# A change to a kernel

A Trainium2 kernel in raw Bass. Each change is traced through the code before it is run; then its result is given, and at the end why.

## The inputs

From the reference program:

~~~python
kernel_name = 'mk_gnn_resnorm_d4_gnn_r8_561e7b'
~~~

The reference program's inputs, by name, type and shape:

~~~text
x: float32 [12500, 16]
src: int32 [412500]
dst: int32 [412500]
edge_attr_16: float32 [412500, 16]
edge_type_8: int32 [412500]
L0_gnn_edge_emb: float32 [8, 256]
L0_gnn_w_ih: float32 [48, 16]
L0_gnn_w_hh: float32 [48, 16]
L0_gnn_b_ih: float32 [48]
L0_gnn_b_hh: float32 [48]
L1_gnn_We: float32 [16, 256]
L1_gnn_be: float32 [256]
L1_gnn_bias: float32 [16]
L2_gnn_W1: float32 [8, 16, 16]
L2_gnn_root1: float32 [16, 16]
L2_gnn_b1: float32 [16]
L2_gnn_W2: float32 [8, 16, 16]
L2_gnn_root2: float32 [16, 16]
L2_gnn_b2: float32 [16]
L3_gnn_W1: float32 [64, 32]
L3_gnn_b1: float32 [64]
L3_gnn_W2: float32 [16, 64]
L3_gnn_b2: float32 [16]
~~~

## The kernel

This version passes the check below. Parts that the changes do not touch are left out, as marked.

~~~python
from contextlib import ExitStack, contextmanager
import concourse.bass as bass
# ... lines 3 to 9 stand in the diff
P = 128
N_NODES = 12500
N_EDGES = 412500
D = 16
TYPES = 8
# ... lines 15 to 19 left out
LOAD_GROUPS = -(-REAL_TILES // P)
TILES = LOAD_GROUPS * P
# ... lines 22 to 24 left out
Q = 4
QUADS = -(-BLOCKS // Q)
C = 5
SPARE = 3
FIFTH = 3277
RING = 8
ATTR_TILES = TILES
GROUP = 320
GROUPS = N_NODES // GROUP
SELF = GROUPS
NT = GROUPS + 1
BATCH = 10
BATCHES = NT // BATCH
SPREAD = 3
HOTS = GROUPS * SPREAD + 1
SLOTS = QUADS * P * NT
TRASH = SLOTS + TILES * P
RW = D + 5
ST_SEL = HOTS * P
ST_KIND = ST_SEL + NT * P
ST_CODE = ST_KIND + NT * 8
ST_SELT = ST_CODE + NT * 4
# ... lines 47 to 54 left out
AW = D + 1
# ... lines 56 to 61 left out
def memory(nc, ctx):
    m = type("Memory", (), {})()
    m.dma_sem = lambda name: ctx.enter_context(nc.semaphore(name))
    sb = lambda name, shape, dt=F32: ctx.enter_context(nc.sbuf_tensor(name, shape, dt))
# ... lines 66 to 70 left out
    m.ident = sb("ident", [P, P])
    m.ident_b = sb("ident_b", [P, P], BF16)
    m.ident_h = sb("ident_h", [P, P], F16)
# ... lines 74 to 77 left out
    m.iota = sb("iota", [P, P])
    m.iota_b = sb("iota_b", [P, P], BF16)
    m.first = sb("first", [P, BLOCKS])
    m.minus_first = sb("minus_first", [P, BLOCKS + 1])
    m.node = sb("node", [P, BLOCKS])
    m.code_of = sb("code_of", [P, SPREAD])
# ... lines 84 to 86 left out
    m.steps = sb("steps", [1, BLOCKS + 3], I32)
    m.last = sb("last", [1, BLOCKS], I32)
# ... lines 89 to 108 left out
    sb = lambda name, shape, dt=F32: ctx.enter_context(nc.sbuf_tensor(name, shape, dt))
# ... lines 110 to 115 left out
def stage_semaphores(nc, prefix):
    with ExitStack() as ctx:
        used = []
        def sem(name):
            used.append(ctx.enter_context(nc.semaphore(f"{prefix}_{name}")))
# ... lines 121 to 127 left out
def load_and_constants(nc, m, e, a, tables, rec, spills):
    with ExitStack() as ctx:
        sb = lambda name, shape, dt=F32: ctx.enter_context(nc.sbuf_tensor(name, shape, dt))
        pb = lambda name, shape: ctx.enter_context(nc.psum_tensor(name, shape, F32))
# ... lines 132 to 142 left out
        has = sb("has", [P, BLOCKS, LOAD_GROUPS])
# ... lines 144 to 163 left out
        rows_ready, cols_in_psum, cols_taken, w0_in_psum, ends_ready, ends_in_psum, span_ready, span_in_psum = (
            sem(n) for n in ("rows_ready", "cols_in_psum", "cols_taken", "w0_in_psum", "ends_ready", "ends_in_psum",
                             "span_ready", "span_in_psum"))
        dve_step = sem("dve_step0")
        n_w = [0]
        with nc.Block() as block:
# ... lines 170 to 301 left out
            def _(dve):
                v = nc.vector
                count = [0]
                def link(ins):
                    count[0] += 1
                    ins.then_inc(dve_step, 1)
                    dve.wait_ge(dve_step, count[0])
# ... lines 309 to 322 left out
                with dve.Fori(0, LOAD_GROUPS) as j:
# ... lines 324 to 326 left out
                    last.then_inc(rows_ready, 1)
# ... lines 328 to 382 left out
                dve.wait_ge(cols_taken, LOAD_GROUPS)
# ... lines 384 to 397 left out
                link(v.tensor_scalar(fa[:, :], ib, -1.0, float(SELF), ALU.mult, ALU.add))
                link(v.tensor_tensor(ia, ia, e.key[:, :], ALU.mult))
                link(v.tensor_tensor(ic, ic, ia, ALU.add))
                link(v.tensor_scalar(e.fields[:, :, 0], ic, 1.0, None, ALU.add))
                link(v.tensor_tensor(fa[:, :], fa[:, :], e.key[:, :], ALU.mult))
                link(v.tensor_tensor(fa[:, :], fa[:, :], ib, ALU.add))
                link(v.tensor_copy(ia, e.fields[:, :, 1]))
                link(v.tensor_scalar(ia, ia, 7, None, ALU.logical_shift_right))
                link(v.tensor_scalar(e.key[:, :], ia, float(P * NT), None, ALU.mult))
                link(v.tensor_tensor(e.key[:, :], e.key[:, :], fa[:, :], ALU.add))
                link(v.tensor_scalar(fa[:, :], e.fields[:, :, 1], float(N_NODES), NOWHERE, ALU.is_ge, ALU.mult))
                link(v.tensor_tensor(e.key[:, :], e.key[:, :], fa[:, :], ALU.add))
# ... lines 410 to 416 stand in the diff
        sem = ctx.enter_context(stage_semaphores(nc, "sort"))
        ring = sb("ring", [P, RING, Q, C, RW])
        idx = sb("idx", [P, RING, Q, C], I32)
# ... lines 420 to 426 left out
        before = sb("before", [P, Q, C, NT])
        rank, off, inside, here, slot, away, part, whole, over = (
            sb(n, [P, Q, C]) for n in ("rank", "off", "inside", "here", "slot", "away", "part", "whole", "over"))
        late_wide = sb("late", [P, Q * (C + 1)], BF16)
        late_of = late_wide.rearrange("p (q c) -> p q c", q=Q)
        late = late_of[:, :, 0:C]
        late_base = sb("late_base", [P, Q])
# ... lines 434 to 442 stand in the diff
        spill_sum = [sb(f"spill_sum{k}", [1, Q]) for k in range(2)]
        zero_rec = sb("zero_rec", [P, RW])
        ends_room = m.own48.rearrange("p b k f -> p (b k f)").bitcast(F8)
# ... lines 446 to 450 left out
        HALF = Q // 2
        ps_count = pb("ps_count", [P, 2, 2, 512])
        ps_sums = ps_count[:, :, :, 0:HALF * (C + 1) * NT].rearrange("p a w (q c g) -> p a w q c g", q=HALF, c=C + 1)
# ... lines 454 to 459 stand in the diff
        ps_rows = pb("ps_rows", [P, 2, 4, P])
        ps_hist = pb("ps_hist", [P, 512])
# ... lines 462 to 480 stand in the diff
            return i0, i1
        def first_tiles(eng, n):
            return [eng.value_load(m.quad_tile0[0:1, bass.ds(n, 1), q:q + 1].squeeze(1), min_val=0, max_val=REAL_TILES - 1)
                    for q in range(Q)]
        def all_steps(eng):
            i0 = eng.value_load(m.quad_steps[0:1, QUADS:QUADS + 1], min_val=1, max_val=1 << 20)
            i1 = eng.value_load(m.quad_steps[0:1, QUADS + 1:QUADS + 2], min_val=RING, max_val=1 << 20)
            return i0, i1
        def tiles(at, n):
            return bass.ds(nc.s_assert_within(at, 0, TILES - n, skip_runtime_bounds_check_because=BOUNDED), n)
        def local(i, i0):
            return nc.s_assert_within(i - i0, 0, TILES // C, skip_runtime_bounds_check_because=BOUNDED) & LOCAL
        def place_of(i):
# ... lines 494 to 503 stand in the diff
                    with sp.Fori(i0, i1) as i:
                        sp.wait_ge(attr_in, i * (16 * Q))
                        sp.sem_inc(sp_passed, 1)
                        sp.wait_ge(scattered, i + 1)
# ... lines 508 to 514 stand in the diff
                    sp.wait_ge(built, b + 1)
                    sp.sem_inc(sp_passed, 1)
# ... lines 517 to 522 stand in the diff
                    sp.wait_ge(rows_taken, b * GROUPS_ALL + GROUPS_ALL + 2)
                    sp.sem_inc(sp_passed, 1)
                    sp.wait_ge(stored, b * 32 + 64)
                    sp.sem_inc(sp_passed, 1)
                    sp.dma_start(stream[bass.ds(b, 1), :, :].squeeze(0), made[:, h, 0:ST_CODE // 2]).then_inc(stored, 16)
                    sp.dma_start(tail[bass.ds(b, 1), :, :].squeeze(0), made[:, h, ST_CODE // 2:]).then_inc(stored, 16)
                def move_blocks(n, blocks):
                    _, i1 = quad_range(sp, n)
                    sp.wait_ge(scattered, i1 + RING)
                    sp.sem_inc(sp_passed, 1)
# ... lines 533 to 538 stand in the diff
                sp.sem_inc(stored, 64)
                sp.wait_ge(ring_made, READY)
                load_attrs(0)
                with sp.Fori(0, QUADS - 1) as n:
                    load_attrs(n + 1)
                    move_blocks(n, Q)
                i0, i1 = all_steps(sp)
                with sp.Fori(i0, i1) as i:
                    sp.wait_ge(attr_in, i * (16 * Q))
                    sp.sem_inc(sp_passed, 1)
# ... lines 549 to 555 stand in the diff
                    n = sp.value_load(m.spill[0:1, Q + 1 + q:Q + 2 + q], min_val=0, max_val=TILES * P)
                    at = nc.s_assert_within(n + SLOTS, 0, TRASH, skip_runtime_bounds_check_because=BOUNDED)
                    sp.dma_start(rec[q][bass.ds(at, P), :], zero_rec[:, :]).then_inc(wiped, 16)
                sp.wait_ge(wiped, 16 * Q)
                sp.wait_ge(stored, (BLOCKS + 2) * 32)
            @block.gpsimd
            def _(pool):
                _, end = all_steps(pool)
                with pool.Fori(0, end, RING) as u:
                    for s in range(RING):
                        pool.wait_ge(fields_ready, u + s + 1)
                        pool.sem_inc(passed, 1)
                        pool.wait_ge(attr_in, u * (16 * Q) + (s + 1) * (16 * Q))
# ... lines 569 to 571 left out
                        for c in range(C):
# ... lines 573 to 578 left out
                            for q in range(Q):
                                nc.gpsimd.indirect_dma_start(
                                    out=rec[q], out_offset=bass.IndirectOffsetOnAxis(ap=idx[:, s, q, c:c + 1], axis=0),
                                    in_=ring[:, s, q, c, :], in_offset=None).then_inc(landed[at & 1], 16)
# ... lines 583 to 587 left out
            def _(act):
                act.sem_inc(scattered, RING - 1)
                act.wait_ge(ring_made, READY)
# ... lines 591 to 595 left out
                def prepare(n):
                    i0, i1 = quad_range(act, n)
                    t0 = first_tiles(act, n)
                    act.wait_ge(scattered, i0 + 1)
                    if not isinstance(n, int):
                        act.wait_ge(hot_made, i0 + n)
                    make_keys(n, i0, 0, t0)
                    with act.Fori(i0, i1) as i:
                        for q in range(Q):
                            now = tiles(t0[q] + local(i, i0) * C, C)
                            last = nc.scalar.copy(ring[:, place_of(i), q, :, D + 1:D + 5].squeeze(1), e.fields[:, now, :])
                        last.then_inc(fields_ready, 1)
                        act.wait_ge(scattered, i + 2)
                        make_keys(n, i + 1, local(i + 1, i0) * C, t0)
                def pads():
                    i0, i1 = all_steps(act)
                    with act.Fori(i0, i1) as i:
# ... lines 613 to 635 stand in the diff
                    for q in range(Q):
                        take_rows(n * Q + q, q & 1)
                pads()
                for b in range((QUADS - 1) * Q, BLOCKS):
                    take_rows(b, b & 1)
            @block.tensor
            def _(pe):
                mm = nc.tensor.matmul
                def count(a):
                    now = bass.ds(a & 1, 1)
                    pe.wait_ge(hot_made, a + 1)
                    pe.wait_ge(taken, a + 1)
                    for w in range(2):
                        mm(ps_count[:, now, w, 0:HALF * (C + 1) * NT].squeeze(1), m.upper_b[:, :],
                           hot_all[:, now, w, :].squeeze(1), start=True, stop=False, skip_group_check=True)
                        for d in range(1, C + 1):
                            last = mm(ps_sums[:, now, w, :, d:C + 1, :].squeeze(1), m.ones_b[:, :],
                                      hots_of[:, now, w, :, 0:C + 1 - d, :].squeeze(1), start=False, stop=d == C,
                                      skip_group_check=True)
                    last.then_inc(counted, 1)
                def count_late(i):
                    pe.wait_ge(late_made, i + 1)
                    mm(ps_late_all[:, 0:Q * (C + 1)], m.upper_b[:, :], late_wide[:, :], start=True, stop=False, skip_group_check=True)
                    for d in range(1, C + 1):
                        last = mm(ps_late_sums[:, :, d:C + 1], m.ones_b[:, :], late_of[:, :, 0:C + 1 - d], start=False,
                                  stop=d == C, skip_group_check=True)
                    last.then_inc(late_counted, 1)
                def one_quad(n):
                    i0, i1 = quad_range(pe, n)
                    count(i0 + n)
                    with pe.Fori(i0, i1) as i:
                        count(i + n + 1)
# ... lines 668 to 697 stand in the diff
                    for q in range(Q):
                        turn(n * Q + q, q & 1)
                        count_sources(n * Q + q, q & 1)
                for b in range((QUADS - 1) * Q, BLOCKS):
                    turn(b, b & 1)
                    count_sources(b, b & 1)
                mm(hist, m.zeros[:, 0:P], m.zeros[:, 0:BLOCKS], start=False, stop=True, skip_group_check=True)\
                    .then_inc(hist_done, 1)
            @block.vector
            def _(dve):
# ... lines 708 to 710 left out
                v.memset(ring[:, :, :, :, :], 1.0).then_inc(ring_made, 1)
                v.memset(late_base[:, :], float(SLOTS)).then_inc(ring_made, 1)
                v.memset(zero_rec[:, :], 0.0).then_inc(ring_made, 1)
                for c in range(C):
                    spare = SPARE - 1 if c == C - 1 else c & 1
                    for made_of in (trash, none):
                        v.tensor_scalar(made_of[:, :, c], m.trash_row[:, :].to_broadcast([P, Q]), float(spare * P), None,
                                        ALU.add).then_inc(ring_made, 1)
                v.tensor_scalar(row_first[:, :], m.first[:, 0:QUADS], float(NT), None, ALU.mult).then_inc(ring_made, 1)
# ... lines 720 to 725 stand in the diff
                dve.sem_inc(rows_taken, 2)
                dve.sem_inc(built, 2)
                def find(i, n):
                    a = i + n
                    now = bass.ds(a & 1, 1)
# ... lines 731 to 733 left out
                    v.tensor_tensor(hots_of[:, now, :, :, 0:C, :].squeeze(1).rearrange("p w q c g -> p (w q) c g"),
                                    keys[:, place_of(i), :, :].squeeze(1).unsqueeze(3).to_broadcast(shape),
                                    row[:, :].unsqueeze(1).unsqueeze(1).to_broadcast(shape), ALU.is_equal).then_inc(hot_made, 1)
                def place(i, n):
                    a = i + n
                    now = bass.ds(a & 1, 1)
                    my_keys = keys[:, place_of(i), :, :].squeeze(1)
                    done = [0]
                    def made_one(ins):
                        done[0] += 1
                        ins.then_inc(step, 1)
# ... lines 745 to 755 left out
                    v.tensor_tensor(base[:, :, :].rearrange("p (w q) g -> p w q g", w=2),
                                    base[:, :, :].rearrange("p (w q) g -> p w q g", w=2),
                                    ps_total[:, now, :, :, :].squeeze(1), ALU.add).then_inc(taken, 1)
# ... lines 759 to 769 left out
                    v.tensor_scalar(late[:, :, :], rank[:, :, :], float(P), None, ALU.is_ge).then_inc(late_made, 1)
# ... lines 771 to 793 left out
                def one_quad(n):
                    i0, i1 = quad_range(dve, n)
                    dve.wait_ge(idx_ready, i0)
# ... lines 797 to 805 left out
                def split_sources(b, h):
                    dve.wait_ge(sources_taken, b + 1)
                    dve.wait_ge(ends_summed, b + 1)
                    dve.sem_inc(dve_passed, 1)
                    for k, (out, w) in enumerate(((hi1, BLOCKS), (lo1, P))):
                        shape = [P, SORT_SHARE, w]
                        last = v.tensor_tensor(out[h], sources[:, h, k, :].unsqueeze(2).to_broadcast(shape),
                                               m.iota[:, 0:w].unsqueeze(1).to_broadcast(shape), ALU.is_equal, saturate=False)
                    last.then_inc(ends_made, 1)
                def build(b, h):
                    now = hots(h)
                    mine = bass.ds(b * SORT_SHARE + ATTR_SHARE * BLOCKS, SORT_SHARE)
# ... lines 818 to 852 stand in the diff
                    one_quad(n + 1)
                    for q in range(Q):
                        build(n * Q + q, q & 1)
                i0, i1 = all_steps(dve)
                with dve.Fori(i0, i1) as i:
                    dve.wait_ge(scattered, i + 1)
                    v.tensor_copy(idx[:, place_of(i), :, :].squeeze(1), none[:, :, :])\
# ... lines 860 to 862 left out
                v.tensor_scalar(spill_f[:, :], late_base[0:1, :], float(P - 1 - SLOTS), float(P), ALU.add, ALU.max)\
# ... lines 864 to 880 left out
                dve.wait_ge(hist_done, 1)
                v.tensor_tensor(m.deg[:, :], m.deg[:, :], hist, ALU.add)
def spill_pass(nc, m, name, rec, table, sums, wide, by_attr):
    cols = wide * D + (0 if by_attr else TYPES)
    with ExitStack() as ctx:
        sb = lambda n, shape, dt=F32: ctx.enter_context(nc.sbuf_tensor(f"{name}_{n}", shape, dt))
        pb = lambda n, shape: ctx.enter_context(nc.psum_tensor(f"{name}_{n}", shape, F32))
        sem = ctx.enter_context(stage_semaphores(nc, name))
# ... lines 889 to 900 left out
        src_ready, turned, same_made, outer_made, sums_ready, place_made, out_ready, step, passed = (
            sem(n) for n in ("src_ready", "turned", "same_made", "outer_made", "sums_ready", "place_made", "out_ready",
                             "step", "passed"))
        rec_in, landed, added = (m.dma_sem(f"{name}_{n}") for n in ("rec_in", "landed", "added"))
        def count(eng):
# ... lines 906 to 908 left out
        with nc.Block() as block:
            @block.sync
            def _(sp):
                n = count(sp)
                for q in range(Q):
                    with sp.Fori(n[q], n[q + 1]) as i:
# ... lines 915 to 917 left out
                        sp.dma_start(recs[:, :], rec[q][bass.ds(at, P), :]).then_inc(rec_in, 16)
# ... lines 919 to 935 left out
            def _(pe):
                n = total(pe)
                with pe.Fori(0, n) as i:
                    pe.wait_ge(rec_in, i * 16 + 16)
# ... lines 940 to 945 left out
            def _(act):
                n = total(act)
                with act.Fori(0, n) as i:
# ... lines 949 to 952 left out
                    nc.scalar.copy(out_rows[:, :], summed[:, :]).then_inc(out_ready, 1)
            @block.vector
            def _(dve):
# ... lines 956 to 959 left out
                with dve.Fori(0, n) as i:
                    dve.wait_ge(rec_in, i * 16 + 16)
                    v.tensor_copy(src[:, :], recs[:, D + 4:D + 5]).then_inc(src_ready, 1)
                    if not by_attr:
                        v.tensor_scalar(outer[:, cols - TYPES:cols], m.iota[:, 1:1 + TYPES], recs[:, D + 3:D + 4], None,
                                        ALU.is_equal).then_inc(step, 1)
# ... lines 966 to 983 left out
def kind_pass(nc, m, name, stream, spilled, layer, by_count=None, count=False, weights=(), width=D):
    cols = TYPES * 3 * D
    cols_all = cols + (TYPES if count else 0)
    sums_w = TYPES * D
    with ExitStack() as ctx:
        sb = lambda n, shape, dt=F32: ctx.enter_context(nc.sbuf_tensor(f"{name}_{n}", shape, dt))
        pb = lambda n, shape: ctx.enter_context(nc.psum_tensor(f"{name}_{n}", shape, F32))
# ... lines 991 to 1015 left out
        def hots(tile):
            return tile[:, :].bitcast(F8)
        with nc.Block() as block:
# ... lines 1019 to 1063 left out
            def _(pe):
                mm = nc.tensor.matmul
                def gather(b, q, h):
                    now = hots(hot[q])
# ... lines 1068 to 1072 left out
                    for n in range(BATCH):
                        j = q * BATCH + n
                        spread = SPREAD if j < GROUPS else 1
                        for k in range(spread):
                            at = n * SPREAD + k
                            rows = m.own48[:, (5 * j >> 1) + k, :, :] if j < GROUPS else own_rows[:, h, :, :]
                            last = mm(got[q & 1][:, n * 3 * D:(n + 1) * 3 * D], now[:, at * P:(at + 1) * P],
                                      rows, start=k == 0, stop=k == spread - 1)
                    last.then_inc(gathered, 1)
                def scatter(b, q, h):
                    now = hots(sel[q])
# ... lines 1084 to 1203 left out
def attr_pass(nc, m, name, stream, rec, spilled, weights):
    cols = AW * D
    share = ATTR_SHARE
    first_tile = 0
    with ExitStack() as ctx:
        sb = lambda n, shape, dt=F32: ctx.enter_context(nc.sbuf_tensor(f"{name}_{n}", shape, dt))
        pb = lambda n, shape: ctx.enter_context(nc.psum_tensor(f"{name}_{n}", shape, F32))
        sem = ctx.enter_context(stage_semaphores(nc, name))
        st = [sb(f"st{h}", [P, ST_SEL // 2], BF16) for h in range(2)]
        recb = [sb(f"recb{h}", [P, NT, RW]) for h in range(2)]
# ... lines 1214 to 1237 left out
        def hots(h):
            return st[h][:, :].bitcast(F8)
        with nc.Block() as block:
# ... lines 1241 to 1264 left out
            def _(pool):
                g = nc.gpsimd
                with nc.Fori(0, BLOCKS, 2, engines=[pool.engine], hint_back_edge=True) as pair:
                    b = nc.s_assert_within(pair, 0, BLOCKS - 2, skip_runtime_bounds_check_because=EVEN)
                    for h in range(2):
                        now = bass.ds((b + h) * share + first_tile, share)
# ... lines 1271 to 1416 left out
def split_pass(nc, m, name, first=False):
# ... lines 1418 to 1420 left out
        step = sem("step")
# ... lines 1422 to 1438 left out
        sb = lambda n, shape, dt=F32: ctx.enter_context(nc.sbuf_tensor(f"{name}_{n}", shape, dt))
        sem = ctx.enter_context(stage_semaphores(nc, name))
        tmp = [sb(f"tmp{n}", [P, BLOCKS, D]) for n in range(4)]
        one = [sb(f"one{n}", [P, BLOCKS]) for n in range(2)]
        step, to_act, from_act, x_ready = (sem(n) for n in ("step", "to_act", "from_act", "x_ready"))
# ... lines 1444 to 1450 left out
                def link(ins):
                    count[0] += 1
                    ins.then_inc(step, 1)
                    dve.wait_ge(step, count[0])
# ... lines 1455 to 1482 left out
def relu_pass(nc, m, table_out):
    h_ready, h_out = m.dma_sem("h_ready"), m.dma_sem("h_out")
    with nc.sbuf_tensor("h_keep", [P, BLOCKS, D], F32) as keep, nc.Block() as block:
# ... lines 1486 to 1499 left out
        step, to_act, from_act = (sem(n) for n in ("step", "to_act", "from_act"))
# ... lines 1501 to 1525 left out
def spill_sheaf_pass(nc, m, rec, table, sums):
    with ExitStack() as ctx:
        sb = lambda n, shape, dt=F32: ctx.enter_context(nc.sbuf_tensor(f"x4_{n}", shape, dt))
        pb = lambda n, shape: ctx.enter_context(nc.psum_tensor(f"x4_{n}", shape, F32))
# ... lines 1530 to 1555 left out
        rows = pb("rows", [P, 4, P])
# ... lines 1557 to 1561 left out
        rec_in, landed, added = (m.dma_sem(f"x4_{n}") for n in ("rec_in", "landed", "added"))
# ... lines 1563 to 1637 left out
                    def link(ins):
                        done[0] += 1
                        ins.then_inc(step, 1)
                        dve.wait_ge(step, i * LINKS + done[0])
# ... lines 1642 to 1680 left out
def slot_sheaf_pass(nc, m, stream, tail):
    K3 = 3 * (D + 1)
    BT = 8
    NB = NT // BT
    SUB = 4
    NS = NT // SUB
    SET = (0, 1, 2, 0, 1)
    with ExitStack() as ctx:
        sb = lambda n, shape, dt=F32: ctx.enter_context(nc.sbuf_tensor(f"sheaf_{n}", shape, dt))
        pb = lambda n, shape: ctx.enter_context(nc.psum_tensor(f"sheaf_{n}", shape, F32))
# ... lines 1691 to 1695 left out
        code = [sb(f"code{q}", [P, BT]) for q in range(NB)]
        own = sb("own", [P, BLOCKS + 2, 2 * K3], BF16)
        side = [sb(f"side{w}", [P, 3 * K3], BF16) for w in range(2)]
# ... lines 1699 to 1740 left out
        def hots(tile):
            return tile[:, :].bitcast(F8)
# ... lines 1743 to 1746 left out
        with nc.Block() as block:
# ... lines 1748 to 1861 left out
            def _(pe):
                mm = nc.tensor.matmul
                def turn(s_all, s):
                    q, first = s >> 1, (s & 1) * SUB
                    now, own_side = hots(gather[q]), side[s // (NS // 2)]
# ... lines 1867 to 1871 left out
                    for k in range(SUB):
                        j = s * SUB + k
                        spread = SPREAD if j < GROUPS else 1
                        for c in range(spread):
                            at = (first + k) * SPREAD + c
                            rows = own[:, (5 * j >> 1) + c, :] if j < GROUPS else own_side[:, K3:3 * K3]
# ... lines 1878 to 1893 left out
                def reflect(s_all, s, n):
                    pe.wait_ge(hid_ready, s_all + 1)
                    if not s & 1:
                        pe.wait_ge(v_taken, n)
                        mm(ps_v, m.ones_b[0:3, :], bias8[0:3, :, :].rearrange("p k c -> p (k c)"), start=True, stop=False,
                           skip_group_check=True)
                    for c in range(SUB):
                        at = ((s & 1) * SUB + c) * 2 * D
                        last = mm(ps_v[:, at:at + 2 * D], hid[s & 1][:, c * P:(c + 1) * P], m.w3v[:, :], start=False, stop=True,
                                  skip_group_check=True)
                    last.then_inc(hid_read, 1)
                def scatter(n, q, b):
                    now = hots(sel[q])
                    pe.wait_ge(split_ready, n + 1)
                    pe.wait_ge(hot_ready, n + 1)
                    if q == 0:
                        pe.wait_ge(finished, b + 1)
                        mm(acc_bank[:, 0:6 * D], m.zeros[:, 0:P], m.zeros[:, 0:6 * D], start=True, stop=False,
                           skip_group_check=True)
                    pe.sem_inc(pe_passed, 1)
                    parts, now_t = msg3[SET[q]], hot_t[SET[q]]
                    for c in range(BT):
                        j = q * BT + c
                        mm(acc, now[:, c * P:(c + 1) * P], parts[:, :, c, 0, :], start=False, stop=False,
                           skip_group_check=True)
# ... lines 1919 to 1927 left out
                def all_sums(start):
                    for n, bank in enumerate(by_src + [acc_bank]):
                        for c in range(2):
                            last = mm(bank[:, c * 256:(c + 1) * 256], m.zeros[:, 0:P], m.zeros[:, 0:256], start=start, stop=not start,
                                      skip_group_check=True)
# ... lines 1933 to 1968 left out
            def _(dve):
                v = nc.vector
                made = [0]
                def link(ins):
                    made[0] += 1
                    ins.then_inc(parts_made, 1)
                    dve.wait_ge(parts_made, made[0])
# ... lines 1976 to 1998 left out
                for p in range(3):
                    at = p * (D + 1)
                    for side_at, out in ((0, 0), (K3, D)):
                        cols = m.ident[0:2 * K3, side_at + at:side_at + at + D]
# ... lines 2003 to 2006 left out
                    for side_at, out in ((D, 2 * D), (K3 + D, 2 * D + 1)):
                        cols = m.ident[0:2 * K3, side_at + at:side_at + at + 1]
# ... lines 2009 to 2023 left out
                def compute(n, k):
# ... lines 2025 to 2058 left out
                    v.tensor_tensor(msg[k][:, :, :, :], xx[:, :, :, :], part[:, :, :, :], ALU.subtract).then_inc(msg_ready, 1)
# ... lines 2060 to 2137 left out
def relational_nodes(m):
    def body(v, link, on_act, tmp, one, per_node):
# ... lines 2140 to 2142 left out
        on_act(v.tensor_tensor(z, h, per_node(one[0]), ALU.subtract), ACT.Exp, e, z)
        on_act(v.tensor_reduce(one[0][:, :], e, AX.X, ALU.add), ACT.Ln, one[1][:, :], one[0][:, :])
        link(v.tensor_tensor(z, z, per_node(one[1]), ALU.subtract))
        link(v.tensor_tensor(y, z, m.x3[:, :, 0:D], ALU.add))
    return body
def gnn_kernel(nc, a, out):
    dram = lambda name, shape, dt=F32: nc.dram_tensor(name, shape, dt, kind="Internal").ap()
    tables = [dram(f"table{n}", (NODE_PAD, D)) for n in range(4)]
# ... lines 2151 to 2156 stand in the diff
    with ExitStack() as ctx:
        m = memory(nc, ctx)
# ... lines 2159 to 2167 stand in the diff
        kind_pass(nc, m, "e0", stream, spills[0], 0, count=True, weights=(m.w0a[:, :], m.w0x[:, :]), width=4 * D)
        node_pass(nc, m, "n0", gru_nodes(m), tables[1])
        split_pass(nc, m, "s1")
        spill_pass(nc, m, "x1", rec, tables[1], spills[1], AW, True)
        attr_pass(nc, m, "e1", stream, rec, spills[1], (m.w1a[:, :], m.w1b[:, :], m.w1c[:, :]))
        node_pass(nc, m, "n1", conv_nodes(m), tables[2])
        split_pass(nc, m, "s2")
        spill_pass(nc, m, "x2", rec, tables[2], spills[2], TYPES, False)
        kind_pass(nc, m, "e2", stream, spills[2], 2, by_count=m.icnt, weights=(m.w2a[:, 0, :], m.w2x[:, 0, :]))
# ... lines 2177 to 2185 left out
def kernel(**inputs):
# ... lines 2187 to 2197 left out
    attr = np.asarray(inputs["edge_attr_16"])
# ... lines 2199 to 2208 left out
~~~

## The check

Each version is built for the chip and then run in the instruction-level simulator with its race detector on. The run must end, and the outputs must be finite and agree with the reference within bounds. A version can fail by a data race, a semaphore race, a deadlock, NaN or inf, wrong values, a read of memory that it has not written, or a refusal by the build. The simulator fills memory that was never written with NaN and refuses most reads of bytes that still belong to an earlier tile.

## Change 1, to the kernel above

~~~diff
--- before.py
+++ after.py
@@ -3,7 +3,7 @@
 import concourse.mybir as mybir
 import numpy as np
 F32, I32, BF16 = mybir.dt.float32, mybir.dt.int32, mybir.dt.bfloat16
-F16, F8 = mybir.dt.float16, mybir.dt.float8e4
+F16, F8, I16 = mybir.dt.float16, mybir.dt.float8e4, mybir.dt.int16
 ALU = mybir.AluOpType
 ACT = mybir.ActivationFunctionType
 AX = mybir.AxisListType
@@ -410,7 +410,7 @@
                 link(v.tensor_copy(m.ident_h[:, :], m.ident[:, :]))
                 link(v.tensor_copy(m.upper_b[:, :], m.upper[:, :]))
                 v.memset(m.ones_b[:, :], 1.0)
-def sort_pass(nc, m, e, attr, rec, stream, tail):
+def sort_pass(nc, m, e, attr, rec, lines, stream, tail):
     with ExitStack() as ctx:
         sb = lambda n, shape, dt=F32: ctx.enter_context(nc.sbuf_tensor(f"sort_{n}", shape, dt))
         pb = lambda n, shape: ctx.enter_context(nc.psum_tensor(f"sort_{n}", shape, F32))
@@ -434,9 +434,13 @@
         none = sb("none", [P, Q, C], I32)
         trash = sb("trash", [P, Q, C])
         recb = sb("recb", [P, 2, NT, RW])
-        code = sb("code", [P, 2, 2, NT], F16)
-        rows_code = sb("rows_code", [P, NT, P], F16)
-        rows_dst = sb("rows_dst", [P, NT, P + 2], F16)
+        cols = sb("cols", [P, 2, 2, 3, NT], F16)
+        square = sb("square", [P, 2, NT])
+        cols_t = sb("cols_t", [3 * NT, 2, P], F16)
+        rows = [sb(f"rows{h}", [3, NT, 2, P], F16) for h in range(2)]
+        window = sb("window", [3, SPREAD + 1, P], F16)
+        window_bias = sb("window_bias", [P, SPREAD + 1])
+        line_at = sb("line_at", [3, SPREAD + 3])
         made = sb("made", [P, 2, ST_BYTES // 2], BF16)
         spill_f = sb("spill_f", [1, Q])
         spill_i = sb("spill_i", [1, Q], I32)
@@ -454,6 +458,7 @@
         ps_before = ps_sums[:, :, :, :, 0:C, :]
         ps_total = ps_sums[:, :, :, :, C, :]
         ps_late_all = pb("ps_late", [P, 512])
+        ps_cols = ps_late_all[0:3 * NT, P:3 * P].rearrange("p (w n) -> p w n", w=2)
         ps_late_sums = ps_late_all[:, 0:Q * (C + 1)].rearrange("p (q c) -> p q c", q=Q)
         ps_late = ps_late_sums[:, :, 0:C]
         ps_late_total = ps_late_sums[:, :, C]
@@ -462,19 +467,23 @@
         hist = ps_hist[:, 0:BLOCKS]
         (keys_ready, fields_ready, idx_ready, scattered, hot_made, counted, taken, late_made, late_counted, step,
          rows_ready, rows_taken, codes_made, built, passed, sp_passed, base_made, ring_made, spill_made,
-         dve_passed, pe_passed, act_passed, sel_t_made, codes_used, sources_taken, ends_made, ends_summed, hist_done) = (
+         dve_passed, pe_passed, act_passed, x_made, squares_made, kinds_made, cols_turned, cols_taken, line_made,
+         sources_taken, ends_made, ends_summed, hist_done) = (
             sem(n) for n in (
                 "keys_ready", "fields_ready", "idx_ready", "scattered", "hot_made", "counted", "taken", "late_made",
                 "late_counted", "step", "rows_ready", "rows_taken", "codes_made", "built", "passed", "sp_passed",
                 "base_made", "ring_made", "spill_made", "dve_passed", "pe_passed",
-                "act_passed", "sel_t_made", "codes_used", "sources_taken", "ends_made", "ends_summed", "hist_done"))
+                "act_passed", "x_made", "squares_made", "kinds_made", "cols_turned", "cols_taken", "line_made",
+                "sources_taken", "ends_made", "ends_summed", "hist_done"))
         landed = [m.dma_sem(f"sort_landed{k}") for k in range(2)]
-        attr_in, rec_in, stored, wiped = (m.dma_sem(f"sort_{n}") for n in ("attr_in", "rec_in", "stored", "wiped"))
+        attr_in, rec_in, lines_out, rows_in, stored, wiped = (
+            m.dma_sem(f"sort_{n}") for n in ("attr_in", "rec_in", "lines_out", "rows_in", "stored", "wiped"))
         LINKS = 14
-        READY = 4 + 2 * C + Q
+        READY = 5 + 2 * C + Q
         ROW_GROUPS = NT // 4
-        GROUPS_ALL = 3 * ROW_GROUPS
-        THIRD = GROUPS // 3
+        SEL_T = SPREAD * ROW_GROUPS
+        GROUPS_ALL = SEL_T + ROW_GROUPS
+        MIDDLE = SPREAD * P // 2
         def quad_range(eng, n):
             i0 = eng.value_load(m.quad_steps[0:1, bass.ds(n, 1)], min_val=0, max_val=1 << 20)
             i1 = eng.value_load(m.quad_steps[0:1, bass.ds(n + 1, 1)], min_val=1, max_val=1 << 20)
@@ -494,10 +503,13 @@
             return bass.ds(i & (RING - 1), 1)
         def hots(h):
             return made[:, h, :].bitcast(F8)
+        def tiles_of(n):
+            w, first = n // ROW_GROUPS, 4 * (n % ROW_GROUPS)
+            return w, first, min(4, (GROUPS if 0 < w < SPREAD else NT) - first)
         with nc.Block() as block:
             @block.sync
             def _(sp):
-                rows = attr.rearrange("(t p) f -> p t f", p=P)
+                edges = attr.rearrange("(t p) f -> p t f", p=P)
                 def load_attrs(n):
                     i0, i1 = quad_range(sp, n)
                     t0 = first_tiles(sp, n)
@@ -508,7 +520,7 @@
                         sp.sem_inc(sp_passed, 1)
                         for q in range(Q):
                             sp.dma_start(ring[:, place_of(i), q, :, 0:D].squeeze(1),
-                                         rows[:, tiles(t0[q] + local(i, i0) * C, C), :]).then_inc(attr_in, 16)
+                                         edges[:, tiles(t0[q] + local(i, i0) * C, C), :]).then_inc(attr_in, 16)
                 def load_records(b, n, q):
                     sp.wait_ge(rec_in, b * 16)
                     sp.sem_inc(sp_passed, 1)
@@ -517,6 +529,15 @@
                     sp.dma_start(recb[:, q & 1, :, :],
                                  rec[q][0:SLOTS, :].rearrange("(n p j) f -> n p j f", p=P, j=NT)
                                  [bass.ds(n, 1), :, :, :].squeeze(0)).then_inc(rec_in, 16)
+                def lay_rows(b, h):
+                    sp.wait_ge(cols_taken, b + 1)
+                    sp.sem_inc(sp_passed, 1)
+                    sp.wait_ge(rows_ready, b * GROUPS_ALL + GROUPS_ALL)
+                    sp.sem_inc(sp_passed, 1)
+                    sp.dma_start(lines[h].rearrange("r j w n -> (r j) w n"), cols_t[:, :, :]).then_inc(lines_out, 16)
+                    sp.wait_ge(lines_out, b * 16 + 16)
+                    sp.sem_inc(sp_passed, 1)
+                    sp.dma_start(rows[h][0:3, :, :, :], lines[h]).then_inc(rows_in, 16)
                 def store(b, h):
                     sp.wait_ge(built, b + 1 + 2)
                     sp.sem_inc(sp_passed, 1)
@@ -533,6 +554,7 @@
                     load_records(n * Q, n, 0)
                     load_records(n * Q + 1, n, 1)
                     for q in range(blocks):
+                        lay_rows(n * Q + q, q & 1)
                         store(n * Q + q, q & 1)
                         if q + 2 < blocks:
                             load_records(n * Q + q + 2, n, q + 2)
@@ -549,7 +571,7 @@
                     sp.wait_ge(scattered, i + 1)
                     sp.sem_inc(sp_passed, 1)
                     for q in range(Q):
-                        sp.dma_start(ring[:, place_of(i), q, :, 0:D].squeeze(1), rows[:, 0:C, :]).then_inc(attr_in, 16)
+                        sp.dma_start(ring[:, place_of(i), q, :, 0:D].squeeze(1), edges[:, 0:C, :]).then_inc(attr_in, 16)
                 move_blocks(QUADS - 1, BLOCKS - (QUADS - 1) * Q)
                 sp.wait_ge(spill_made, 1)
                 for q in range(Q):
@@ -613,23 +635,28 @@
                         act.wait_ge(scattered, i + 1)
                         nc.scalar.copy(ring[:, place_of(i), 0, :, D + 1:D + 5].squeeze(1), e.fields[:, 0:C, :]).then_inc(fields_ready, 1)
                 def take_rows(b, h):
+                    act.wait_ge(cols_turned, b + 3)
+                    act.wait_ge(lines_out, b * 16)
+                    nc.scalar.copy(cols_t[:, :, :], ps_cols).then_inc(cols_taken, 1)
+                    act.wait_ge(stored, b * 32 + 32)
+                    act.sem_inc(act_passed, 1)
+                    now = hots(h)
+                    by_window = now[:, 0:GROUPS * SPREAD * P].rearrange("p (j k n) -> p j k n", k=SPREAD, n=P)
                     for n in range(GROUPS_ALL):
-                        at = 4 * (n % ROW_GROUPS)
-                        act.wait_ge(rows_ready, b * GROUPS_ALL + n + 1)
-                        if n < ROW_GROUPS:
-                            if n == 0:
-                                act.wait_ge(sel_t_made, b)
-                            nc.scalar.copy(rows_dst[:, at:at + 4, 0:P], ps_rows[:, n & 1, :, :]).then_inc(rows_taken, 1)
-                        elif n < 2 * ROW_GROUPS:
-                            if n == ROW_GROUPS:
-                                act.wait_ge(codes_used, b)
-                            nc.scalar.copy(rows_code[:, at:at + 4, :], ps_rows[:, n & 1, :, :]).then_inc(rows_taken, 1)
+                        w, first, count = tiles_of(n)
+                        act.wait_ge(rows_ready, b * GROUPS_ALL + (n + 1 + 2 * GROUPS_ALL))
+                        act.sem_inc(act_passed, 1)
+                        if n < SEL_T and first + count == NT:
+                            nc.scalar.activation(now[:, (HOTS - 1) * P:HOTS * P], ps_rows[:, n & 1, count - 1, :], ACT.Relu,
+                                                 bias=window_bias[:, w:w + 1], saturate=False)
+                            count -= 1
+                        if n < SEL_T:
+                            out = by_window[:, first:first + count, w, :]
                         else:
-                            if n == 2 * ROW_GROUPS:
-                                act.wait_ge(stored, b * 32 + 32)
-                            act.sem_inc(act_passed, 1)
-                            nc.scalar.copy(hots(h)[:, ST_SEL + at * P:ST_SEL + (at + 4) * P].rearrange("p (k n) -> p k n", n=P),
-                                           ps_rows[:, n & 1, :, :], saturate=False).then_inc(rows_taken, 1)
+                            at = ST_SELT + first * P
+                            out = now[:, at:at + 4 * P].rearrange("p (k n) -> p k n", n=P)
+                        nc.scalar.activation(out, ps_rows[:, n & 1, 0:count, :], ACT.Relu, bias=window_bias[:, w:w + 1],
+                                             saturate=False).then_inc(rows_taken, 1)
                 prepare(0)
                 with act.Fori(0, QUADS - 1) as n:
                     prepare(n + 1)
@@ -668,30 +695,30 @@
                         count_late(i)
                 def turn(b, h):
                     pe.wait_ge(codes_made, b + 1)
+                    pe.wait_ge(cols_taken, b)
+                    for what in range(2):
+                        last = mm(ps_cols[:, what, :], cols[:, h, what, :, :].rearrange("p r j -> p (r j)"), m.ident_h[:, :],
+                                  start=True, stop=True, skip_group_check=True)
+                    last.then_inc(cols_turned, 1)
+                    pe.wait_ge(rows_in, b * 16 + 16)
+                    pe.sem_inc(pe_passed, 1)
                     for n in range(GROUPS_ALL):
+                        w, first, count = tiles_of(n)
+                        what = int(w >= SPREAD)
                         pe.wait_ge(rows_taken, b * GROUPS_ALL + n + 1)
-                        if n == 2 * ROW_GROUPS:
-                            pe.wait_ge(sel_t_made, b + 1)
-                        if n >= 2 * ROW_GROUPS:
-                            pe.sem_inc(pe_passed, 1)
-                        for k in range(4):
-                            j = 4 * (n % ROW_GROUPS) + k
-                            if n < 2 * ROW_GROUPS:
-                                what = 1 - n // ROW_GROUPS
-                                last = mm(ps_rows[:, n & 1, k, :], code[:, h, what, j:j + 1].to_broadcast([P, P]),
-                                          m.ident_h[:, :], start=True, stop=True)
-                            else:
-                                last = mm(ps_rows[:, n & 1, k, :], hots(h)[:, ST_SELT + j * P:ST_SELT + (j + 1) * P],
-                                          m.ident_b[:, :], start=True, stop=True)
-                        last.then_inc(rows_ready, 1)
+                        mm(ps_rows[:, n & 1, 0:count, :], window[:, w, :], rows[h][:, first:first + count, what, :],
+                           start=True, stop=True).then_inc(rows_ready, 1)
                 def count_sources(b, h):
                     pe.wait_ge(ends_made, b + 1)
                     pe.sem_inc(pe_passed, 1)
                     for n in range(SORT_SHARE):
                         last = mm(hist, lo1[h][:, n, :], hi1[h][:, n, :], start=False, stop=False, skip_group_check=True)
                     last.then_inc(ends_summed, 1)
+                pe.wait_ge(ring_made, READY)
                 mm(hist, m.zeros[:, 0:P], m.zeros[:, 0:BLOCKS], start=True, stop=False, skip_group_check=True)
                 pe.sem_inc(ends_summed, 2)
+                pe.sem_inc(cols_turned, 2)
+                pe.sem_inc(rows_ready, 2 * GROUPS_ALL)
                 one_quad(0)
                 with pe.Fori(0, QUADS - 1) as n:
                     one_quad(n + 1)
@@ -720,6 +747,25 @@
                 for q in range(Q):
                     v.tensor_scalar(key_bias[:, :, q], m.minus_first[:, 0:QUADS], 3.0 * NT, -float(q * P * NT), ALU.mult, ALU.add)\
                         .then_inc(ring_made, 1)
+                laid = [0]
+                def link(ins):
+                    laid[0] += 1
+                    ins.then_inc(line_made, 1)
+                    dve.wait_ge(line_made, laid[0])
+                starts = [1.0 - MIDDLE + w * P for w in range(SPREAD)] + [0.0]
+                for w, start in enumerate(starts):
+                    v.tensor_scalar(line_at[:, w:w + 1], m.ident[0:3, 2:3], 2.0 * start, None, ALU.mult)
+                    link(v.tensor_scalar(window_bias[:, w:w + 1], m.node[:, 0:1], start, None, ALU.add))
+                link(v.tensor_tensor(window_bias[:, :], window_bias[:, :], window_bias[:, :], ALU.mult))
+                v.tensor_scalar(window_bias[:, :], window_bias[:, :], -1.0, 1.0, ALU.mult, ALU.add)
+                v.tensor_scalar(line_at[:, SPREAD + 2:SPREAD + 3], m.ident[0:3, 2:3], 2.0, None, ALU.mult)
+                link(v.tensor_tensor(line_at[:, SPREAD + 1:SPREAD + 2], m.ident[0:3, 0:1], m.ident[0:3, 1:2], ALU.add))
+                link(v.tensor_tensor(line_at[:, 0:SPREAD + 1], line_at[:, 0:SPREAD + 1],
+                                     line_at[:, SPREAD + 1:SPREAD + 2].to_broadcast([3, SPREAD + 1]), ALU.subtract))
+                for w in range(SPREAD + 1):
+                    link(v.tensor_scalar(window[:, w, :], m.iota[0:3, :], line_at[:, SPREAD + 2:SPREAD + 3],
+                                         line_at[:, w:w + 1], ALU.mult, ALU.add))
+                dve.sem_inc(ring_made, 1)
                 dve.wait_ge(ring_made, READY)
                 dve.sem_inc(counted, 2)
                 dve.sem_inc(taken, 2)
@@ -818,35 +864,30 @@
                     v.tensor_copy(sources[:, h, 0, :], m.src_hi[:, mine])
                     v.tensor_copy(sources[:, h, 1, :], m.src_lo[:, mine]).then_inc(sources_taken, 1)
                     dve.wait_ge(rec_in, b * 16 + 16)
-                    v.tensor_copy(code[:, h, 0, :], recb[:, h, :, D + 1:D + 2].squeeze(2))
-                    v.tensor_scalar(code[:, h, 1, :], recb[:, h, :, D + 2:D + 3].squeeze(2), m.minus_first[:, bass.ds(b, 1)],
-                                    None, ALU.add).then_inc(codes_made, 1)
+                    dve.wait_ge(cols_turned, b + 1)
+                    x = cols[:, h, :, 2, :]
+                    v.tensor_scalar(x[:, 0, :], recb[:, h, :, D + 1:D + 2].squeeze(2), -float(MIDDLE), None, ALU.add)
+                    v.tensor_scalar(x[:, 1, :], recb[:, h, :, D + 2:D + 3].squeeze(2), m.minus_first[:, bass.ds(b, 1)], -1.0,
+                                    ALU.add, ALU.max).then_inc(x_made, 1)
+                    dve.wait_ge(x_made, b + 1)
+                    v.tensor_tensor(cols[:, h, :, 0, :], x, x, ALU.mult)
+                    v.tensor_tensor(square[:, :, :], x, x, ALU.mult).then_inc(squares_made, 1)
+                    dve.wait_ge(squares_made, b + 1)
+                    v.tensor_tensor(cols[:, h, :, 1, :], square[:, :, :], cols[:, h, :, 0, :], ALU.subtract).then_inc(codes_made, 1)
                     split_sources(b, h)
                     dve.wait_ge(stored, b * 32 + 32)
                     dve.sem_inc(dve_passed, 1)
                     v.tensor_copy(made[:, h, ST_CODE // 2:ST_SELT // 2].bitcast(F32), recb[:, h, :, D + 1:D + 2].squeeze(2))
                     v.tensor_tensor(now[:, ST_KIND:ST_CODE].rearrange("p (j t) -> p j t", t=TYPES),
                                     m.iota[:, 1:1 + TYPES].unsqueeze(1).to_broadcast([P, NT, TYPES]),
-                                    recb[:, h, :, D + 3:D + 4].to_broadcast([P, NT, TYPES]), ALU.is_equal, saturate=False)
-                    dve.wait_ge(rows_taken, b * GROUPS_ALL + ROW_GROUPS + 2)
-                    dve.sem_inc(dve_passed, 1)
-                    sel_t = now[:, ST_SELT:ST_SELT + NT * P].rearrange("p (j n) -> p j n", n=P)
-                    for js in (slice(0, NT - 1), slice(NT - 1, NT)):
-                        last = v.tensor_scalar(sel_t[:, js, :], rows_dst[:, js, 0:P], m.node[:, 0:1], None, ALU.is_equal,
-                                               saturate=False)
-                    last.then_inc(sel_t_made, 1)
-                    hot3 = now[:, 0:GROUPS * SPREAD * P].rearrange("p (j k n) -> p j k n", k=SPREAD, n=P)
-                    for w in range(3):
-                        js = slice(w * THIRD, (w + 1) * THIRD)
-                        dve.wait_ge(rows_taken, b * GROUPS_ALL + ROW_GROUPS + ((w + 1) * THIRD + 3) // 4 + 2)
-                        dve.sem_inc(dve_passed, 1)
-                        for k in range(SPREAD):
-                            v.tensor_scalar(hot3[:, js, k, :], rows_code[:, js, :], m.code_of[:, k:k + 1], None, ALU.is_equal,
-                                            saturate=False)
-                    v.tensor_scalar(now[:, (HOTS - 1) * P:HOTS * P], rows_code[:, SELF, :], m.code_of[:, 0:1], None,
-                                    ALU.is_equal, saturate=False).then_inc(codes_used, 1)
-                    dve.wait_ge(sel_t_made, b + 1)
-                    dve.wait_ge(codes_used, b + 1)
+                                    recb[:, h, :, D + 3:D + 4].to_broadcast([P, NT, TYPES]), ALU.is_equal, saturate=False)\
+                        .then_inc(kinds_made, 1)
+                    v.tensor_tensor(now[:, ST_SEL:ST_KIND].rearrange("p (j n) -> p j n", n=P),
+                                    m.iota_b[:, :].unsqueeze(1).to_broadcast([P, NT, P]),
+                                    x[:, 1, :].unsqueeze(2).to_broadcast([P, NT, P]), ALU.is_equal, saturate=False)\
+                        .then_inc(kinds_made, 1)
+                    dve.wait_ge(kinds_made, b * 2 + 2)
+                    dve.wait_ge(codes_made, b + 1)
                     dve.sem_inc(built, 1)
                 one_quad(0)
                 with dve.Fori(0, QUADS - 1) as n:
@@ -2151,6 +2192,7 @@
     table3 = dram("table_sheaf", (NODE_PAD, X3W))
     sums = [dram(f"sums{k}", (NODE_PAD + P, D)) for k in range(2)]
     rec = [dram(f"rec{q}", (TRASH + SPARE * P, RW)) for q in range(Q)]
+    lines = [dram(f"lines{h}", (3, NT, 2, P), F16) for h in range(2)]
     stream = dram("stream", (BLOCKS, P, ST_CODE // 2), BF16)
     tail = dram("tail", (BLOCKS, P, (ST_BYTES - ST_CODE) // 2), BF16)
     spills = [dram(f"spill{n}", (NODE_PAD + P, AW * D if n == 1 else TYPES * D + TYPES)) for n in range(4)]
@@ -2159,9 +2201,9 @@
         with ExitStack() as edges:
             e = type("EdgeKeys", (), {})()
             e.key = edges.enter_context(nc.sbuf_tensor("key", [P, TILES], F32))
-            e.fields = edges.enter_context(nc.sbuf_tensor("fields", [P, TILES, 4], F32))
+            e.fields = edges.enter_context(nc.sbuf_tensor("fields", [P, TILES, 4], I16))
             load_and_constants(nc, m, e, a, tables, rec, spills + sums)
-            sort_pass(nc, m, e, a["attr"], rec, stream, tail)
+            sort_pass(nc, m, e, a["attr"], rec, lines, stream, tail)
         memory_after_sort(nc, ctx, m)
         split_pass(nc, m, "s0", first=True)
         spill_pass(nc, m, "x0", rec, tables[0], spills[0], TYPES, False)
~~~

### Trace

1. Hunks in order.
- `I16` added; `sort_pass` takes `lines`.
- `code`, `rows_code`, `rows_dst` give way to `cols`, `square`, `cols_t`, `rows[h]`, `window`, `window_bias`, `line_at`.
- `ps_cols`: a view of `ps_late_all`, columns 128..383, 120 partitions.
- New semaphores `x_made`, `squares_made`, `kinds_made`, `cols_turned`, `cols_taken`, `line_made`, `lines_out`, `rows_in`; `READY` +1; `GROUPS_ALL` 30 to 40; `SEL_T` 30; `MIDDLE` 192.
- `tiles_of`; `edges` rename; SP `lay_rows` before `store`.
- ACT `take_rows`: copy of `ps_cols`, Relu out of `ps_rows` into `made`.
- PE `turn`: two matmuls into `ps_cols`, 40 into `ps_rows`; start credits 2 and 80.
- DVE constants; DVE `build` writes `cols` and the ST_SEL region.
- DRAM `lines`; `e.fields` becomes I16.

2. Sizes. GROUPS = 39, NT = 40, HOTS = 118. `tiles_of(9)` = (0, 36, 4), `tiles_of(19)` = (1, 36, 3), `tiles_of(29)` = (2, 36, 3), `tiles_of(39)` = (3, 36, 4). Only n = 9 meets `first + count == NT` under `n < SEL_T`: tile 39 goes to hot 117, then count 3 covers j = 36..38. All 118 hots and 40 ST_SELT tiles are written.

3. Space per partition. Removed: 320 + 10240 + 10400 = 20960 bytes. Added: 960 + 320 + 512 + 2 × 20480 + 1024 + 16 + 24 = 43816. REAL_TILES is left out; 412500 edges give about 3223 tiles, so TILES about 3328, and `fields` drops from 53248 to 26624. Net about −3.8 KB. PSUM gains no tensor.

4. `ring_made`. The setup ends with `dve.sem_inc(ring_made, 1)`, matching READY +1. It follows the waits of `link` on the four `window` writes. The unlinked `window_bias * -1 + 1` and the unlinked `line_at` writes are each followed by a linked instruction; the Trainium skill, "PSUM — Partial Sum Buffer", gives VectorE a strict FIFO queue, and ACT and PE wait for READY. Does `line_at[:, w]` (unlinked) precede its read? The link on `window_bias[:, w]` directly behind it is waited on. Closed on that wait, subject to how the detector credits an unlinked instruction.

5. `cols` and `cols_t`. `cols_turned` starts at 2. Build b waits `cols_turned >= b + 1`, that is turn b−2 has read `cols[h]`. ACT waits `b + 3`: turn b done. PE waits `cols_taken >= b` before overwriting `ps_cols`. ACT waits `lines_out >= b * 16` before overwriting `cols_t`; SP waits `cols_taken >= b + 1` before reading it. `square` is single: build b+1 writes it after `dve.wait_ge(codes_made, b + 1)` at the end of build b. Each pair has its wait.

6. `rows[h]`, `lines[h]`. `rows_ready` starts at 80. SP waits `b * 40 + 40`: b = 0, 1 pass on credit; b = 2 needs 120, so all 40 matmuls of block 0, the last reader of `rows[0]`. That also implies PE passed `rows_in >= 16`, so `lines[0]` was read. ACT waits `b * 40 + n + 81`: matmul n of block b. `rows_taken` starts at 2; PE waits `b * 40 + n + 1`, so group n−2 of the same bank is taken; `store` waits `b * 40 + 42`, all of block b. Counts agree.

7. `rows_in`: can two loads be in flight? Load b+1 is issued after `store(b)`, which waits for ACT's 40 groups of block b, each behind PE's `rows_in >= b * 16 + 16`. One at a time. `lines_out` is waited on by SP directly. No mixed count.

8. Deadlock. Block 0: build 0 needs `rec_in` 16, then `stored >= 32` (credit 64); turn 0 makes `ps_cols`; ACT copies; SP lays rows; PE runs; store 0. Block 2: `load_records` follows store 0; build 2 waits `stored >= 96`, store 0; turn 1 depends only on build 1. Across quads, ACT `prepare(n + 1)` and PE `one_quad(n + 1)` come before the blocks, as SP's `load_attrs` does. No cycle seen.

9. The bank of `ps_late_all`. It is [128, 512] fp32, one bank; `ps_late_sums` is columns 0..23, `ps_cols` 128..383, partitions 0..119, all four quadrants. The Trainium skill, "PSUM — Partial Sum Buffer", states that two engines on one bank and quadrant at once collide even on disjoint columns. Pairs:
- PE `turn` writing `ps_cols` against DVE reading `ps_late` in `place`: turn b waits `codes_made >= b + 1`, raised in build b, after the whole `one_quad(n + 1)` on DVE. DVE's next `place` read needs `count_late` of the next quad, which PE issues after its turns. Ordered.
- ACT copying `ps_cols` for block b against `count_late` of the next quad: PE passes `rows_in >= b * 16 + 16` in turn b; that load follows `cols_taken >= b + 1` through SP. So the copy is complete before PE leaves the turn. DVE's later reads follow `late_counted`. Ordered.
- ACT copy against DVE's earlier `ps_late` reads: through `codes_made`, PE, `cols_turned`. The reading lines of `place` are left out.
The suspicion closes. The `start=True` clears fall outside any open group: `count_late` is issued whole, and both `ps_cols` matmuls are single.

10. `made[h]`. ACT waits `stored >= b * 32 + 32` (store b−2) before writing; DVE likewise. Regions are disjoint: ACT hots and ST_SELT, DVE ST_SEL, ST_KIND, ST_CODE. `built` follows `kinds_made >= 2b + 2`, behind the code copy. `recb` reuse waits on `built`.

11. Values. The matmul gives −hi − lo + 2(p+s)x, the bias 1 − (p+s)², total 1 − (x − p − s)²; Relu is 1 on a match, 0 otherwise. With s = −191 + 128w, code = p + 1 + 128w; the values of `code_of` are left out, though `ic + 1.0` fits. `m.node[:, 0]` equals p by its old use. |x| ≤ 192 gives x² ≤ 36864 < 65504; 2(p+s) ≤ 384 is exact in F16; lo is a small integer. An empty code 0 gives x = −192, no match.

12. Range of `x[:, 1]`. It is clamped below at −1 only. Do slots hold a destination 256 or more above `first[b]`? Then x² overflows F16, hi = inf, lo = −inf, NaN follows. The key uses dst >> 7, so real records lie in 0..127. The fill of empty slots in `rec` is left out; a destination below `first[b]` clamps to −1, which the `max` suits.

13. I16 `fields`. Node ids reach 12499, below 32767. Padding is tested `is_ge N_NODES`; its value and the other writers of `fields` are left out. ACT reading I16 and writing F32 is not measured in what the Trainium skill says; SBUF offsets are 2-byte aligned.

14. Operands. `rows[h][:, first:first + count, what, :]` steps within the partition, 512 columns at most, one bank. The cols matmul has 120 stationary columns and output from partition 0. DMAs carry no cast, and `lines[h]` is written before it is read. `turn` drops `pe_passed` increments, yet consecutive `rows_taken` waits have a matmul between them.

15. Weighing. No printed line gives a certain fault. The riskiest new access is ACT's read of `ps_cols` in the bank of `ps_late`, closed by `sp.wait_ge(cols_taken, b + 1)` with `pe.wait_ge(rows_in, b * 16 + 16)`. Remaining possibilities, in order: a builder refusal around I16, a race report on unlinked setup writes, F16 overflow on unseen fills. The version is expected to pass.

Verdict before the run: it passes the check (chance of passing: 62 in 100).

### Result

The version passed the check. It also gave the right result on a Trainium2 chip.

## Why change 1 passed

A near version was refused by the build:

~~~text
ValueError: I-796: neuron-cc cannot compile the DMA traced at kernel.py:538. Its destination access pattern on sort_rows0 is [[256, 40], [1, 256]] ([step, count] in elements, after Bass reshaped it to match the other side), starting at element 0. Dim 0 has a step of 256, but dim 0 on SB visits partitions, which are 10240 elements apart in this tensor. To stay inside one partition, make that partition dim 0 with a count of 1 and put the steps in later dims, for example tile[p : p + 1, :].rearrange("o (a b) -> o a b", b=...). To visit several partitions, step a multiple of 10240 elements, or issue one DMA for each step of dim 0.
[cut]
~~~

From that version to this one (the hunks that bear on the fault; one other is left out):

~~~diff
--- before.py
+++ after.py
@@ -411,5 +411,5 @@
                 link(v.tensor_copy(m.upper_b[:, :], m.upper[:, :]))
                 v.memset(m.ones_b[:, :], 1.0)
-def sort_pass(nc, m, e, attr, rec, stream, tail):
+def sort_pass(nc, m, e, attr, rec, lines, stream, tail):
     with ExitStack() as ctx:
         sb = lambda n, shape, dt=F32: ctx.enter_context(nc.sbuf_tensor(f"sort_{n}", shape, dt))
@@ -477,6 +477,6 @@
                 "sources_taken", "ends_made", "ends_summed", "hist_done"))
         landed = [m.dma_sem(f"sort_landed{k}") for k in range(2)]
-        attr_in, rec_in, rows_in, stored, wiped = (
-            m.dma_sem(f"sort_{n}") for n in ("attr_in", "rec_in", "rows_in", "stored", "wiped"))
+        attr_in, rec_in, lines_out, rows_in, stored, wiped = (
+            m.dma_sem(f"sort_{n}") for n in ("attr_in", "rec_in", "lines_out", "rows_in", "stored", "wiped"))
         LINKS = 14
         READY = 5 + 2 * C + Q
@@ -535,7 +535,8 @@
                     sp.wait_ge(rows_ready, b * GROUPS_ALL + GROUPS_ALL)
                     sp.sem_inc(sp_passed, 1)
-                    for r in range(3):
-                        sp.dma_start(rows[h][r:r + 1, :, :, :].squeeze(0), cols_t[r * NT:(r + 1) * NT, :, :])\
-                            .then_inc(rows_in, 16)
+                    sp.dma_start(lines[h].rearrange("r j w n -> (r j) w n"), cols_t[:, :, :]).then_inc(lines_out, 16)
+                    sp.wait_ge(lines_out, b * 16 + 16)
+                    sp.sem_inc(sp_passed, 1)
+                    sp.dma_start(rows[h][0:3, :, :, :], lines[h]).then_inc(rows_in, 16)
                 def store(b, h):
                     sp.wait_ge(built, b + 1 + 2)
@@ -636,5 +637,5 @@
                 def take_rows(b, h):
                     act.wait_ge(cols_turned, b + 3)
-                    act.wait_ge(rows_in, b * 48)
+                    act.wait_ge(lines_out, b * 16)
                     nc.scalar.copy(cols_t[:, :, :], ps_cols).then_inc(cols_taken, 1)
                     act.wait_ge(stored, b * 32 + 32)
@@ -700,5 +701,5 @@
                                   start=True, stop=True, skip_group_check=True)
                     last.then_inc(cols_turned, 1)
-                    pe.wait_ge(rows_in, b * 48 + 48)
+                    pe.wait_ge(rows_in, b * 16 + 16)
                     pe.sem_inc(pe_passed, 1)
                     for n in range(GROUPS_ALL):
@@ -2192,4 +2193,5 @@
     sums = [dram(f"sums{k}", (NODE_PAD + P, D)) for k in range(2)]
     rec = [dram(f"rec{q}", (TRASH + SPARE * P, RW)) for q in range(Q)]
+    lines = [dram(f"lines{h}", (3, NT, 2, P), F16) for h in range(2)]
     stream = dram("stream", (BLOCKS, P, ST_CODE // 2), BF16)
     tail = dram("tail", (BLOCKS, P, (ST_BYTES - ST_CODE) // 2), BF16)
@@ -2202,5 +2204,5 @@
             e.fields = edges.enter_context(nc.sbuf_tensor("fields", [P, TILES, 4], I16))
             load_and_constants(nc, m, e, a, tables, rec, spills + sums)
-            sort_pass(nc, m, e, a["attr"], rec, stream, tail)
+            sort_pass(nc, m, e, a["attr"], rec, lines, stream, tail)
         memory_after_sort(nc, ctx, m)
         split_pass(nc, m, "s0", first=True)
~~~

The weakest place is the relayout from `cols_t` (120 partitions of 2 × 128 = 256 elements) into `rows[h]` (3 partitions of 40 × 256 = 10240 elements).

The near version did it SBUF to SBUF, writing `rows[h][r:r + 1, :, :, :].squeeze(0)`. The squeeze drops the partition dim, so the tile index (40 steps of 256) becomes dim 0. That is the pattern `[[256, 40], [1, 256]]` in the message, which refuses it because dim 0 on SB visits partitions 10240 elements apart.

The rule comes from the message. The Trainium skill, "DMA: Bandwidth & Descriptors", agrees: the partition is taken from dim 0 only, and such blocking belongs in separate DMAs or on the DRAM side.

This version regroups on the DRAM side. `lines[h].rearrange("r j w n -> (r j) w n")` receives `cols_t[:, :, :]`, and `rows[h][0:3, :, :, :]` is loaded from `lines[h]`, so both SBUF operands keep partitions in dim 0. The same page states that one queue does not order two DMAs; `sp.wait_ge(lines_out, b * 16 + 16)` orders the read-back (removal not run). The counts follow the new shape: one load a block, hence `rows_in` at `b * 16 + 16`, and ACT overwrites `cols_t` only after `lines_out` reaches `b * 16`. The chip run gave the right result.

The trace in hindsight. The forecast was right. Steps 5 to 9 decided it by closing the waits and the shared bank. The trace never tested dim 0 of the two new DMA patterns, the point on which the near version was refused; step 14 checked only cast and order.

Step 11 is right in "2(p+s) ≤ 384": for w = 2, s = 65, so p + s reaches 127 + 65 = 192 and 384 holds, while the minimum is −382; recounted, the step stands. Step 8 is false in "turn 1 depends only on build 1": turn 1 also waits for `cols_taken` at 1, for `rows_in` at 32 (a load that SP issues after store 0) and for `rows_taken`. None of these waits on a later block, so the step's finding of no cycle stands.

Steps 3, 9, 11, 12 and 13 rested on left-out lines (`REAL_TILES`, `place`, `code_of`, fills, padding). The result settles, for these inputs, I16 `fields`, the unlinked setup writes and F16 overflow.

To carry over. When a change moves data between partitions and the free dim by DMA, write out each SBUF-side access pattern and check that dim 0 is still the partition dim, above all after a `squeeze(0)`. If the regrouping goes through DRAM, check that the read-back waits on the write's full completion count.
